# Half-weighted feed-forward, random-feature attention, half-weighted feed-forward, with per-sequence weight updates

A Trainium2 kernel in raw Bass, and a series of changes to it. Each change is traced through the code, then its result is given.

The kernel works on 8 chunks of 512 tokens, and `X` holds three slots per chunk: the input, the sum after the first feed-forward block, and the sum after attention. Every engine walks the same generator `plan`, acts on the stages that concern it, and meets the others through counting semaphores. DVE and POOL compute layer-norm statistics and residual sums, ACT evaluates Gelu and Exp and splits operands, and PE transposes and multiplies into eight PSUM banks, four of them in `quad`. SP sends sixteen normalised token rows per sequence through `token_rows`, from which DVE and POOL build the updated feed-forward weights. Attention adds a constant to the normalised input in `xa` and a matching `vs` to the weights, so that the biases come out of the products themselves.

## The inputs

The reference program's inputs, by name, type and shape:

~~~text
L0_attn_x: float32 [4, 1024, 128]
L0_attn_Wq: float32 [128, 128]
L0_attn_bq: float32 [128]
L0_attn_Wk: float32 [128, 128]
L0_attn_bk: float32 [128]
L0_attn_Wv: float32 [128, 128]
L0_attn_bv: float32 [128]
L0_attn_Wo: float32 [128, 128]
L0_attn_bo: float32 [128]
L0_attn_R: float32 [8, 8]
L0_ffn_W1: float32 [512, 128]
L0_ffn_b1: float32 [512]
L0_ffn_W2: float32 [128, 512]
L0_ffn_b2: float32 [128]
L0_ffn_scale: float32 []
~~~

## The kernel

This version passes the check below.

~~~python
import numpy as np
from contextlib import ExitStack
import concourse.bass as bass
from concourse import mybir
ALU = mybir.AluOpType
ACT = mybir.ActivationFunctionType
AX = mybir.AxisListType
F32 = mybir.dt.float32
F32R = mybir.dt.float32r
P = 128
D = 128
H = 512
NB, SEQ = 4, 1024
HEADS, HD = 16, 8
TOK = 512
NT = TOK // P
CHUNKS = NB * SEQ // TOK
PER_B = SEQ // TOK
HB = H // P
LORA = 4
LN_EPS, Z_EPS = 1e-5, 1e-8
FC = 2 * CHUNKS
def plan(engine):
    yield "load", 0
    yield "stats", 0
    yield "norm", 0
    yield "rows", 0
    yield "stats", 1
    yield "turn", 0
    yield "norm", 1
    yield "w1", 0
    yield "w2", 0
    for s in range(3 * CHUNKS):
        yield "step", s
        if s < CHUNKS or s >= 2 * CHUNKS:
            f = s if s < CHUNKS else s - CHUNKS
            k = f % CHUNKS
            if f == CHUNKS + 1:
                yield "mix", (NB - 1, 0)
            if k < CHUNKS - 1:
                yield "turn", f + 1
            if k < CHUNKS - 2:
                yield "stats", f + 2
            yield "up", (f, 0)
            if f == CHUNKS + 1:
                yield "mix", (NB - 1, 1)
            if f < CHUNKS and f >= 2:
                yield "astats", f - 2
            yield "up", (f, 1)
            if f == CHUNKS + 1:
                yield "mix", (NB - 1, 2)
            if f < CHUNKS and f >= 3:
                yield "aturn", f - 3
            if k < CHUNKS - 2:
                yield "norm", f + 2
                if k % PER_B == 0:
                    yield "rows", (f + 2) // PER_B
            if f == 0:
                yield "constants", 0
                yield "split weights", 0
            if f == CHUNKS:
                yield "gram", CHUNKS - 1
            if k > 0:
                yield "down", (f - 1, 0)
            if f == CHUNKS:
                yield "qturn", CHUNKS - 1
            if f == CHUNKS + 1:
                yield "mix", (NB - 1, 3)
            yield "up", (f, 2)
            if k % PER_B == 1 and k < CHUNKS - 1:
                yield "w1", (f + 1) // PER_B
                yield "w2", (f + 1) // PER_B
            yield "up", (f, 3)
            if f < CHUNKS and f >= 2:
                yield "anorm", f - 2
            if k > 0:
                yield "down", (f - 1, 1)
                yield "down", (f - 1, 2)
                yield "down", (f - 1, 3)
            if f == CHUNKS + 1:
                yield "o", CHUNKS - 2
                yield "o", CHUNKS - 1
            if f == FC - 1:
                for n in range(NT):
                    yield "down", (f, n)
        else:
            a = s - CHUNKS
            b = a // PER_B - 1
            mixing = a % PER_B == 1 and a >= 3
            if a in (CHUNKS - 3, CHUNKS - 2):
                yield "stats", a + 3
            if a < 2:
                yield "astats", a + CHUNKS - 2
            yield "qk", (a, 0)
            yield "qk", (a, 1)
            if mixing:
                yield "mix", (b, 0)
            if a < 3:
                yield "aturn", a + CHUNKS - 3
            yield "feat", (a, 0)
            if a > 0:
                yield "exp", (a - 1, 1)
                yield "z", a - 1
            if a in (CHUNKS - 3, CHUNKS - 2):
                yield "norm", a + 3
                if a == CHUNKS - 3:
                    yield "rows", NB
            if a == 0:
                for m in range(NT):
                    yield "down", (CHUNKS - 1, m)
            yield "qk", (a, 2)
            if mixing:
                yield "mix", (b, 1)
            if a < 2:
                yield "anorm", a + CHUNKS - 2
            yield "qk", (a, 3)
            if mixing:
                yield "mix", (b, 2)
            yield "feat", (a, 1)
            yield "exp", (a, 0)
            if a > 0:
                yield "gram", a - 1
            if mixing:
                yield "mix", (b, 3)
            if a > 0:
                yield "qturn", a - 1
            if mixing:
                yield "o", a - 3
                yield "o", a - 2
            if a == CHUNKS - 2:
                yield "turn", CHUNKS
            if a == CHUNKS - 1:
                yield "w1", NB
                yield "w2", NB
                yield "exp", (a, 1)
                yield "z", a
def stats(dve, i, x, bst, mv, veps, s_bst, s_mv, s_veps, s_rstd, s_xn):
    if i >= 2:
        dve.wait_ge(s_rstd, i - 1)
        dve.wait_ge(s_xn, i - 1)
    for n in range(NT):
        ins = dve.bn_stats(bst[:, i % 2, n], x[:, n])
    ins.then_inc(s_bst, 1)
    dve.wait_ge(s_bst, i + 1)
    for n in range(NT):
        ins = dve.bn_aggr(mv[:, i % 2, n], bst[:, i % 2, n])
    ins.then_inc(s_mv, 1)
    dve.wait_ge(s_mv, i + 1)
    dve.tensor_scalar(veps[:, i % 2], mv[:, i % 2, :, 1], LN_EPS, None, ALU.add).then_inc(s_veps, 1)
def build(nc, x, w1t_in, w2t_in, wa_in, cols_in, rows_in, r_in, out, token_rows):
    ctx = ExitStack()
    with ctx:
        def sb(name, shape, dt=F32):
            return ctx.enter_context(nc.sbuf_tensor(name, shape, dt))
        def sem(name):
            return ctx.enter_context(nc.semaphore(name))
        X = sb("X", [P, 3 * CHUNKS, NT, D])
        bst = sb("bst", [P, 2, NT, 6])
        mv = sb("mv", [P, 2, NT, 2])
        veps = sb("veps", [P, 2, NT])
        rstd = sb("rstd", [P, 2, NT])
        mhalf = sb("mhalf", [P, NT])
        table = sb("table", [P, 1])
        xn = sb("xn", [P, 2, NT, D])
        xh = sb("xh", [P, 2, TOK], F32R)
        xl = sb("xl", [P, 2, TOK], F32R)
        abst = sb("abst", [P, 2, NT, 6])
        amv = sb("amv", [P, 2, NT, 2])
        aveps = sb("aveps", [P, 2, NT])
        arstd = sb("arstd", [P, 2, NT])
        amr = sb("amr", [P, 2, NT])
        anmr = sb("anmr", [P, 2, NT])
        xa = sb("xa", [P, CHUNKS, NT, D])
        xah = sb("xah", [P, CHUNKS, TOK], F32R)
        xal = sb("xal", [P, CHUNKS, TOK], F32R)
        gl = sb("gl", [P, 2, HB, TOK])
        w1t = sb("w1t", [P, H])
        w2n = sb("w2n", [P, HB, D])
        w2t = sb("w2t", [P, HB, D])
        ev = sb("ev", [P, 2 * LORA, D])
        od = sb("od", [P, 2 * LORA])
        scl = sb("scl", [P, 2 * LORA])
        w1r = sb("w1r", [P, LORA, D])
        w1h = sb("w1h", [P, 2, H], F32R)
        w1l = sb("w1l", [P, 2, H], F32R)
        w2m = sb("w2m", [P, LORA, D])
        w2e = sb("w2e", [P, 2, HB, D])
        cols = sb("cols", [P, HB + 3])
        rows = sb("rows", [P, 2 * D + 1])
        b2h = sb("b2h", [P, D])
        ident = sb("ident", [P, P])
        bd = sb("bd", [P, HEADS, HD])
        rrep = sb("rrep", [P, HD])
        irbd = sb("irbd", [P, 2, P])
        wa = sb("wa", [P, 4, D])
        wsum = sb("wsum", [P, 3])
        vd = sb("vd", [P, 3])
        vs = sb("vs", [P, 3])
        wb = sb("wb", [P, 3, D])
        wv2 = sb("wv2", [P, D])
        wah = sb("wah", [P, TOK], F32R)
        wal = sb("wal", [P, TOK], F32R)
        sq = sb("sq", [P, 2, 4, P])
        s8 = sb("s8", [P, 2, 4 * HEADS])
        ex = sb("ex", [P, 2, 4, P])
        qk = sb("qk", [P, 2, NT, 2, P])
        zs = sb("zs", [P, 2, NT * HEADS])
        zr = sb("zr", [P, NT, HEADS])
        qn = sb("qn", [P, 2, NT, P])
        qt = sb("qt", [P, 4, TOK])
        gs = sb("gs", [P, D])
        gt = sb("gt", [P, D])
        kvm = sb("kvm", [P, D])
        kvt = sb("kvt", [P, D])
        mo = sb("mo", [P, D])
        def bank(name):
            return ctx.enter_context(nc.psum_tensor(name, [P, TOK], F32))
        ps_t = bank("ps_t")
        quad = ctx.enter_context(nc.psum_tensor("quad", [P, NT, TOK], F32))
        ps_h = [quad[:, 0], quad[:, 1]]
        ps_y = [quad[:, 2], quad[:, 3]]
        ps_g, ps_r, ps_m = bank("ps_g"), bank("ps_r"), bank("ps_m")
        ps_o = [ps_t] * (CHUNKS - 4) + [ps_m] * 3 + [ps_r]
        ld_x = [sem(f"ld_x{c}") for c in range(CHUNKS)]
        ld_w1, ld_w2, ld_cols, ld_rows, ld_wa, ld_r = [sem(f"ld_{n}") for n in ("w1", "w2", "cols", "rows", "wa", "r")]
        k_exp, k_sel, k_zero, k_id, k_bd0, k_bd1, k_bd = [sem(f"k_{n}") for n in ("exp", "sel", "zero", "id", "bd0", "bd1", "bd")]
        k_scl, k_b2h, k_w2t, k_rbd, k_wsum, k_vd = [sem(f"k_{n}") for n in ("scl", "b2h", "w2t", "rbd", "wsum", "vd")]
        k_vs, k_wb, k_war, k_wv, k_wah, k_wal, k_wv2 = [sem(f"k_{n}") for n in ("vs", "wb", "war", "wv", "wah", "wal", "wv2")]
        s_bst, s_mv, s_veps, s_rstd, s_xn, s_xt, s_hi, s_lo, s_xb = [
            sem(f"s_{n}") for n in ("bst", "mv", "veps", "rstd", "xn", "xt", "hi", "lo", "xb")]
        s_u, s_gelu, s_d = sem("s_u"), sem("s_gelu"), sem("s_d")
        s_x1, s_x3 = sem("s_x1"), sem("s_x3")
        s_rows, s_ev = sem("s_rows"), sem("s_ev")
        s_od, s_w1r, s_w1h, s_w1, s_w2m, s_w2 = [sem(f"s_{n}") for n in ("od", "w1r", "w1h", "w1", "w2m", "w2")]
        a_bst, a_mv, a_veps, a_rstd, a_mr, a_nmr, a_xn, a_xt, a_hi, a_lo, a_xb = [
            sem(f"a_{n}") for n in ("bst", "mv", "veps", "rstd", "mr", "nmr", "xn", "xt", "hi", "lo", "xb")]
        s_qk = sem("s_qk")
        s_sq, s_red, s_sub, s_exp = [sem(f"s_{n}") for n in ("sq", "red", "sub", "exp")]
        s_zs, s_ze, s_zr, s_qn, s_qt, s_qte, s_g, s_o, s_x2 = [
            sem(f"s_{n}") for n in ("zs", "ze", "zr", "qn", "qt", "qte", "g", "o", "x2")]
        m_gs, m_gtp, m_gt, m_kv, m_kvm, m_ktp, m_kt, m_mp, m_mo = [
            sem(f"m_{n}") for n in ("gs", "gtp", "gt", "kv", "kvm", "ktp", "kt", "mp", "mo")]
        s_out = sem("s_out")
        def chunk_of(t, c):
            flat = t.rearrange("b s d -> (b s) d")
            return flat[c * TOK:(c + 1) * TOK, :].rearrange("(n p) d -> p n d", p=P)
        def wait(eng, s, n):
            if n > 0:
                eng.wait_ge(s, n)
        def xslot(f):
            return f if f < CHUNKS else f + CHUNKS
        def halves(p, which):
            return quad[:, 2 * p:2 * p + 2, :].rearrange("p n (k w d) -> p w (n k) d", k=2, w=2)[:, which]
        def flat(t):
            return t.rearrange("p n d -> p (n d)")
        def heads(t):
            return t.rearrange("p n (h d) -> p n h d", h=HEADS)
        block = ctx.enter_context(nc.Block())
        @block.sync
        def _(sp):
            sp.dma_start(X[:, 0], chunk_of(x, 0)).then_inc(ld_x[0], 16)
            sp.dma_start(rows[:], rows_in.partition_broadcast(P)).then_inc(ld_rows, 16)
            sp.dma_start(X[:, 1], chunk_of(x, 1)).then_inc(ld_x[1], 16)
            sp.dma_start(wa[:], wa_in).then_inc(ld_wa, 16)
            sp.dma_start(X[:, 2], chunk_of(x, 2)).then_inc(ld_x[2], 16)
            for stage, i in plan("sp"):
                if stage == "rows":
                    sp.wait_ge(s_xn, PER_B * i + 1)
                    sp.dma_start(token_rows[i], xn[1:1 + 4 * LORA, 0, 0, :]).then_inc(s_rows, 16)
                    sp.wait_ge(s_rows, 16 * (i + 1))
                    wait(sp, s_w1r, LORA * i)
                    wait(sp, s_w2m, i)
                    even = token_rows[i].rearrange("(n two) d -> two n d", two=2)[0]
                    sp.dma_start(ev[:], even.partition_broadcast(P)).then_inc(s_ev, 16)
                    if i == 0:
                        for c in range(3, CHUNKS):
                            sp.dma_start(X[:, c], chunk_of(x, c)).then_inc(ld_x[c], 16)
                if stage == "down" and i[0] >= CHUNKS and i[1] == NT - 1:
                    c = i[0] - CHUNKS
                    parts = 2 if c == CHUNKS - 1 else 1
                    for h in range(parts):
                        tiles = slice(NT // parts * h, NT // parts * (h + 1))
                        sp.wait_ge(s_x3, c + h + 1)
                        sp.dma_start(chunk_of(out, c)[:, tiles], X[:, xslot(i[0]), tiles]).then_inc(s_out, 16)
            sp.wait_ge(s_out, 16 * (CHUNKS + 1))
        @block.gpsimd
        def _(pool):
            pool.memset(mhalf[:], -0.5).then_inc(k_exp, 1)
            pool.memset(ident[:], 0.0).then_inc(k_zero, 1)
            pool.wait_ge(k_zero, 1)
            pool.affine_select(out=ident[:], in_=ident[:], compare_op=ALU.not_equal, fill=1.0, base=0,
                               pattern=[[-1, P]], channel_multiplier=1).then_inc(k_id, 1)
            pool.memset(irbd[:, 0], 0.0).then_inc(k_zero, 1)
            pool.wait_ge(k_zero, 2)
            pool.affine_select(out=irbd[:, 0], in_=irbd[:, 0], compare_op=ALU.not_equal, fill=1.0, base=0,
                               pattern=[[-1, P]], channel_multiplier=1).then_inc(k_id, 1)
            pool.memset(bd[:], 1.0).then_inc(k_bd0, 1)
            pool.wait_ge(k_bd0, 1)
            pool.affine_select(out=bd[:], in_=bd[:], compare_op=ALU.is_ge, fill=0.0, base=0,
                               pattern=[[-HD, HEADS], [0, HD]], channel_multiplier=1).then_inc(k_bd1, 1)
            pool.wait_ge(k_bd1, 1)
            pool.affine_select(out=bd[:], in_=bd[:], compare_op=ALU.is_ge, fill=0.0, base=HD - 1,
                               pattern=[[HD, HEADS], [0, HD]], channel_multiplier=-1).then_inc(k_bd, 1)
            for stage, i in plan("pool"):
                if stage == "stats":
                    pool.wait_ge(s_veps, i + 1)
                    if i == 0:
                        pool.wait_ge(k_exp, 1)
                    wait(pool, s_xn, i - 1)
                    pool.tensor_tensor(rstd[:, i % 2], veps[:, i % 2], mhalf[:], ALU.pow).then_inc(s_rstd, 1)
                if stage == "astats":
                    pool.wait_ge(a_veps, i + 1)
                    wait(pool, a_xn, i - 1)
                    pool.tensor_tensor(arstd[:, i % 2], aveps[:, i % 2], mhalf[:], ALU.pow).then_inc(a_rstd, 1)
                if stage == "norm":
                    pool.wait_ge(s_xn, i + 1)
                    if i == 0:
                        pool.wait_ge(k_b2h, 1)
                    pool.tensor_tensor(X[:, xslot(i)], X[:, xslot(i)], b2h[:].unsqueeze(1).to_broadcast([P, NT, D]),
                                       ALU.add).then_inc(s_xb, 1)
                if stage == "anorm":
                    pool.wait_ge(a_xn, i + 1)
                    pool.tensor_tensor(X[:, CHUNKS + i], X[:, CHUNKS + i],
                                       rows[:, D:2 * D].unsqueeze(1).to_broadcast([P, NT, D]), ALU.add).then_inc(a_xb, 1)
                if stage == "w2":
                    pool.wait_ge(s_ev, 16 * (i + 1))
                    pool.wait_ge(s_od, i + 1)
                    wait(pool, s_w2, i)
                    pool.tensor_tensor(w2m[:], ev[:, LORA:2 * LORA],
                                       od[:, LORA:2 * LORA].unsqueeze(2).to_broadcast([P, LORA, D]),
                                       ALU.mult).then_inc(s_w2m, 1)
                    pool.wait_ge(s_w2m, i + 1)
                    if i == 0:
                        pool.wait_ge(k_w2t, 1)
                    wait(pool, s_d, NT * PER_B * (i - 1))
                    pool.tensor_tensor(w2e[:, i % 2], flat(w2m[:]).rearrange("p (o k) -> p k o", k=HB),
                                       w2t[:], ALU.add).then_inc(s_w2, 1)
                if stage == "z":
                    pool.wait_ge(s_zr, i + 1)
                    wait(pool, s_qt, i - 1)
                    pool.tensor_tensor(heads(qn[:, i % 2]), heads(qk[:, i % 2, :, 0, :]),
                                       zr[:].unsqueeze(3).to_broadcast([P, NT, HEADS, HD]),
                                       ALU.mult).then_inc(s_qn, 1)
        @block.scalar
        def _(act):
            act.dma_start(w1t[:], w1t_in).then_inc(ld_w1, 16)
            act.dma_start(w2n[:], w2t_in).then_inc(ld_w2, 16)
            act.dma_start(cols[:], cols_in).then_inc(ld_cols, 16)
            act.dma_start(rrep[:], r_in.partition_broadcast(HEADS)).then_inc(ld_r, 16)
            act.wait_ge(k_exp, 1)
            act.activation(table[:], mhalf[:, 0:1], ACT.Gelu)
            for stage, i in plan("act"):
                if stage == "load":
                    act.wait_ge(ld_w2, 16)
                    act.activation(flat(w2t[:]), flat(w2n[:]), ACT.Copy, scale=0.5).then_inc(k_w2t, 1)
                if stage == "split weights":
                    act.wait_ge(k_war, 1)
                    act.activation(wah[:], ps_r[:], ACT.Copy).then_inc(k_wah, 1)
                if stage == "turn":
                    act.wait_ge(s_xt, i + 1)
                    wait(act, s_u, HB * (i - 1))
                    act.activation(xh[:, i % 2], ps_t[:], ACT.Copy).then_inc(s_hi, 1)
                if stage == "aturn":
                    act.wait_ge(a_xt, i + 1)
                    act.activation(xah[:, i], ps_m[:], ACT.Copy).then_inc(a_hi, 1)
                if stage == "anorm":
                    act.wait_ge(a_nmr, i + 1)
                    for n in range(NT):
                        ins = act.activation(xa[:, i, n], X[:, CHUNKS + i, n], ACT.Identity,
                                             bias=anmr[:, i % 2, n:n + 1], scale=arstd[:, i % 2, n:n + 1])
                    ins.then_inc(a_xn, 1)
                if stage == "up":
                    f, j = i
                    act.wait_ge(s_u, HB * f + j + 1)
                    if j == 0:
                        wait(act, s_d, NT * (f - 1))
                        if f == 0:
                            act.wait_ge(ld_cols, 16)
                    act.activation(gl[:, f % 2, j], ps_h[j % 2], ACT.Gelu, bias=cols[:, j:j + 1]).then_inc(s_gelu, 1)
                if stage == "feat":
                    a, p = i
                    act.wait_ge(s_qk, NT * a + 2 * p + 2)
                    wait(act, s_red, 2 * a + p - 1)
                    act.activation(sq[:, p], halves(p, 0), ACT.Square, scale=0.25).then_inc(s_sq, 1)
                if stage == "exp":
                    a, p = i
                    act.wait_ge(s_sub, 2 * a + p + 1)
                    if p == 0:
                        wait(act, s_g, a - 1)
                        wait(act, s_qn, a - 1)
                    act.activation(qk[:, a % 2, 2 * p:2 * p + 2].rearrange("p n k d -> p (n k) d"), ex[:, p],
                                   ACT.Exp).then_inc(s_exp, 1)
                if stage == "qturn":
                    act.wait_ge(s_qt, i + 1)
                    wait(act, s_o, i - 3)
                    act.activation(qt[:, i % 4], ps_r[:], ACT.Copy).then_inc(s_qte, 1)
                if stage == "gram" and i % PER_B == PER_B - 1:
                    b = i // PER_B
                    act.wait_ge(s_g, i + 1)
                    wait(act, m_gtp, b)
                    act.activation(gs[:], ps_g[:, 0:D], ACT.Copy).then_inc(m_gs, 1)
        @block.vector
        def _(dve):
            for stage, i in plan("dve"):
                if stage == "constants":
                    dve.wait_ge(k_bd, 1)
                    dve.wait_ge(ld_r, 16)
                    dve.scalar_tensor_tensor(out=irbd[:, 1].rearrange("p (h d) -> p h d", h=HEADS),
                                             in0=rrep[:].unsqueeze(1).to_broadcast([P, HEADS, HD]),
                                             scalar=float(HD) ** -0.5, in1=bd[:], op0=ALU.mult,
                                             op1=ALU.mult).then_inc(k_rbd, 1)
                    dve.wait_ge(ld_wa, 16)
                    dve.tensor_reduce(wsum[:], wa[:, 0:3], AX.X, ALU.add).then_inc(k_wsum, 1)
                    dve.wait_ge(k_wsum, 1)
                    dve.wait_ge(ld_cols, 16)
                    dve.tensor_tensor(vd[:], cols[:, HB:HB + 3], wsum[:], ALU.subtract).then_inc(k_vd, 1)
                    dve.wait_ge(k_vd, 1)
                    dve.tensor_scalar(vs[:], vd[:], 1.0 / D, None, ALU.mult).then_inc(k_vs, 1)
                    dve.wait_ge(k_vs, 1)
                    for k in range(3):
                        ins = dve.tensor_scalar(wb[:, k], wa[:, k], vs[:, k:k + 1], None, ALU.add)
                    ins.then_inc(k_wb, 1)
                if stage == "split weights":
                    dve.wait_ge(k_wah, 1)
                    dve.tensor_tensor(wal[:], ps_r[:], wah[:].bitcast(F32), ALU.subtract).then_inc(k_wal, 1)
                    dve.wait_ge(k_wv, 1)
                    dve.tensor_copy(wv2[:], ps_g[:, 0:D]).then_inc(k_wv2, 1)
                if stage == "stats":
                    if i < CHUNKS:
                        dve.wait_ge(ld_x[i], 16)
                    else:
                        dve.wait_ge(s_x2, i - CHUNKS + 1)
                    stats(dve, i, X[:, xslot(i)], bst, mv, veps, s_bst, s_mv, s_veps, s_rstd, s_xn)
                if stage == "norm":
                    dve.wait_ge(s_rstd, i + 1)
                    wait(dve, s_xt, i - 1)
                    wait(dve, s_rows, 16 * (i // PER_B))
                    for n in range(NT):
                        ins = dve.tensor_scalar(xn[:, i % 2, n], X[:, xslot(i), n], mv[:, i % 2, n, 0:1],
                                                rstd[:, i % 2, n:n + 1], ALU.subtract, ALU.mult)
                    ins.then_inc(s_xn, 1)
                    if i == 0:
                        dve.wait_ge(ld_rows, 16)
                        dve.tensor_scalar(b2h[:], rows[:, 0:D], 0.5, None, ALU.mult).then_inc(k_b2h, 1)
                        s = rows[:, 2 * D:2 * D + 1].to_broadcast([P, LORA])
                        dve.tensor_copy(scl[:, 0:LORA], s).then_inc(k_scl, 1)
                        dve.tensor_scalar(scl[:, LORA:], s, 0.5, None, ALU.mult).then_inc(k_scl, 1)
                if stage == "astats":
                    dve.wait_ge(s_x1, i + 1)
                    stats(dve, i, X[:, CHUNKS + i], abst, amv, aveps, a_bst, a_mv, a_veps, a_rstd, a_xn)
                if stage == "anorm":
                    dve.wait_ge(a_rstd, i + 1)
                    wait(dve, a_xn, i - 1)
                    dve.tensor_tensor(amr[:, i % 2], amv[:, i % 2, :, 0], arstd[:, i % 2], ALU.mult).then_inc(a_mr, 1)
                    dve.wait_ge(a_mr, i + 1)
                    dve.tensor_scalar(anmr[:, i % 2], amr[:, i % 2], -1.0, 1.0, ALU.mult, ALU.add).then_inc(a_nmr, 1)
                if stage == "turn":
                    dve.wait_ge(s_hi, i + 1)
                    wait(dve, s_u, HB * (i - 1))
                    dve.tensor_tensor(xl[:, i % 2], ps_t[:], xh[:, i % 2].bitcast(F32), ALU.subtract).then_inc(s_lo, 1)
                    if i % PER_B == 0:
                        w = i // PER_B
                        if w == 0:
                            dve.wait_ge(k_scl, 2)
                        wait(dve, s_w2m, w)
                        wait(dve, s_w1r, LORA * w)
                        dve.tensor_tensor(od[:], ps_t[:, 2:2 + 4 * LORA:2], scl[:], ALU.mult).then_inc(s_od, 1)
                if stage == "aturn":
                    dve.wait_ge(a_hi, i + 1)
                    dve.tensor_tensor(xal[:, i], ps_m[:], xah[:, i].bitcast(F32), ALU.subtract).then_inc(a_lo, 1)
                if stage == "w1":
                    dve.wait_ge(s_od, i + 1)
                    if i == 0:
                        dve.wait_ge(ld_w1, 16)
                        dve.wait_ge(k_sel, 1)
                    else:
                        dve.wait_ge(s_ev, 16 * (i + 1))
                        dve.wait_ge(s_w1, LORA * i)
                    even = ps_m[:].rearrange("p (j d) -> p j d", j=LORA) if i == 0 else ev
                    for j in range(LORA + 2):
                        if j < LORA:
                            dve.scalar_tensor_tensor(out=w1r[:, j], in0=even[:, j], scalar=od[:, j:j + 1],
                                                     in1=w1t[:, j * D:(j + 1) * D], op0=ALU.mult,
                                                     op1=ALU.add).then_inc(s_w1r, 1)
                        if 1 <= j <= LORA:
                            dve.wait_ge(s_w1r, LORA * i + j)
                            if j == 1:
                                wait(dve, s_u, HB * PER_B * (i - 1))
                            dve.tensor_copy(w1h[:, i % 2, (j - 1) * D:j * D], w1r[:, j - 1]).then_inc(s_w1h, 1)
                        if j >= 2:
                            blk = slice((j - 2) * D, (j - 1) * D)
                            dve.wait_ge(s_w1h, LORA * i + j - 1)
                            dve.tensor_tensor(w1l[:, i % 2, blk], w1r[:, j - 2], w1h[:, i % 2, blk].bitcast(F32),
                                              ALU.subtract).then_inc(s_w1, 1)
                if stage == "down" and i[1] == NT - 1:
                    f = i[0]
                    to = CHUNKS + f if f < CHUNKS else xslot(f)
                    dve.wait_ge(s_xb, f + 1)
                    parts = 2 if f == FC - 1 else 1
                    for h in range(parts):
                        tiles, part = NT // parts, TOK // parts
                        dve.wait_ge(s_d, NT * f + tiles * (h + 1))
                        dve.tensor_tensor(flat(X[:, to, tiles * h:tiles * (h + 1)]),
                                          (ps_g if h == 1 else ps_y[f % 2])[:, part * h:part * (h + 1)],
                                          flat(X[:, xslot(f), tiles * h:tiles * (h + 1)]), ALU.add).then_inc(
                            s_x1 if f < CHUNKS else s_x3, 1)
                if stage == "feat":
                    a, p = i
                    dve.wait_ge(s_sq, 2 * a + p + 1)
                    dve.tensor_reduce(s8[:, p], sq[:, p].rearrange("p u (h d) -> p (u h) d", h=HEADS),
                                      AX.X, ALU.add).then_inc(s_red, 1)
                    dve.wait_ge(s_red, 2 * a + p + 1)
                    wait(dve, s_exp, 2 * a + p - 1)
                    dve.tensor_tensor(heads(ex[:, p]), heads(halves(p, 1)),
                                      s8[:, p].rearrange("p (u h) -> p u h", u=4).unsqueeze(3).to_broadcast([P, 4, HEADS, HD]),
                                      ALU.subtract).then_inc(s_sub, 1)
                if stage == "z":
                    dve.wait_ge(s_exp, 2 * i + 2)
                    dve.tensor_reduce(zs[:, 0], heads(qk[:, i % 2, :, 0, :]), AX.X, ALU.add).then_inc(s_zs, 1)
                    dve.wait_ge(s_zs, i + 1)
                    dve.tensor_scalar(zs[:, 1], zs[:, 0], Z_EPS, None, ALU.add).then_inc(s_ze, 1)
                    dve.wait_ge(s_ze, i + 1)
                    wait(dve, s_qn, i)
                    dve.reciprocal(flat(zr[:]), zs[:, 1]).then_inc(s_zr, 1)
                if stage == "mix":
                    b, k = i
                    if k == 0:
                        dve.wait_ge(m_gtp, b + 1)
                        dve.tensor_copy(gt[:], ps_m[:, 0:D]).then_inc(m_gt, 1)
                    if k == 1:
                        dve.wait_ge(m_kv, b + 1)
                        dve.tensor_tensor(kvm[:], ps_m[:, D:2 * D], flat(bd[:]), ALU.mult).then_inc(m_kvm, 1)
                    if k == 2:
                        dve.wait_ge(m_ktp, b + 1)
                        dve.tensor_copy(kvt[:], ps_m[:, 2 * D:3 * D]).then_inc(m_kt, 1)
                    if k == 3:
                        dve.wait_ge(m_mp, b + 1)
                        wait(dve, s_o, PER_B * b)
                        dve.tensor_copy(mo[:], ps_m[:, 3 * D:4 * D]).then_inc(m_mo, 1)
                if stage == "o":
                    dve.wait_ge(s_o, i + 1)
                    dve.wait_ge(a_xb, i + 1)
                    dve.tensor_tensor(flat(X[:, 2 * CHUNKS + i]), ps_o[i][:], flat(X[:, CHUNKS + i]),
                                      ALU.add).then_inc(s_x2, 1)
        @block.tensor
        def _(pe):
            for stage, i in plan("pe"):
                if stage == "split weights":
                    pe.wait_ge(k_wb, 1)
                    pe.wait_ge(k_id, 2)
                    pe.wait_ge(k_rbd, 1)
                    for k in range(2):
                        ins = pe.matmul(ps_r[:, 2 * k * D:2 * (k + 1) * D], wb[:, k], flat(irbd[:]), start=True, stop=True)
                    ins.then_inc(k_war, 1)
                    pe.transpose(ps_g[:, 0:D], wb[:, 2], ident[:]).then_inc(k_wv, 1)
                if stage == "turn":
                    pe.wait_ge(s_xn, i + 1)
                    if i == 0:
                        pe.wait_ge(k_id, 1)
                    wait(pe, s_lo, i)
                    wait(pe, s_od, (i + 1) // PER_B)
                    if i == CHUNKS:
                        pe.wait_ge(s_x2, CHUNKS - 4)
                    for n in range(NT):
                        ins = pe.transpose(ps_t[:, n * P:(n + 1) * P], xn[:, i % 2, n], ident[:])
                    ins.then_inc(s_xt, 1)
                    if i == 0:
                        for j in range(LORA):
                            ins = pe.matmul(ps_m[:, j * D:(j + 1) * D], ident[:, 2 * j + 1:2 * j + 2].to_broadcast([P, P]),
                                            xn[:, 0, 0], start=True, stop=True)
                        ins.then_inc(k_sel, 1)
                if stage == "aturn":
                    pe.wait_ge(a_xn, i + 1)
                    wait(pe, a_lo, i)
                    if i == 0:
                        pe.wait_ge(s_w1r, LORA)
                    for n in range(NT):
                        ins = pe.transpose(ps_m[:, n * P:(n + 1) * P], xa[:, i, n], ident[:])
                    ins.then_inc(a_xt, 1)
                if stage == "up":
                    f, j = i
                    if j == 0:
                        pe.wait_ge(s_lo, f + 1)
                        if f == CHUNKS:
                            pe.wait_ge(s_sub, 2 * CHUNKS)
                    pe.wait_ge(s_w1, LORA * (f // PER_B) + j + 1)
                    wait(pe, s_gelu, HB * f + j - 1)
                    blk, w = slice(j * P, (j + 1) * P), f // PER_B % 2
                    pe.matmul(ps_h[j % 2], w1h[:, w, blk], xh[:, f % 2], start=True, stop=False)
                    pe.matmul(ps_h[j % 2], w1h[:, w, blk], xl[:, f % 2], start=False, stop=False)
                    pe.matmul(ps_h[j % 2], w1l[:, w, blk], xh[:, f % 2], start=False, stop=True).then_inc(s_u, 1)
                if stage == "down":
                    f, n = i
                    if n == 0:
                        pe.wait_ge(s_gelu, HB * (f + 1))
                        pe.wait_ge(s_w2, f // PER_B + 1)
                        wait(pe, s_x1, min(f - 1, CHUNKS))
                        wait(pe, s_x3, f - 1 - CHUNKS)
                    y = ps_g if f == FC - 1 and n >= NT // 2 else ps_y[f % 2]
                    for j in range(HB):
                        ins = pe.matmul(y[:, n * P:(n + 1) * P], gl[:, f % 2, j, n * P:(n + 1) * P], w2e[:, f // PER_B % 2, j],
                                        start=(j == 0), stop=(j == HB - 1))
                    ins.then_inc(s_d, 1)
                if stage == "qk":
                    a, n = i
                    if n == 0:
                        pe.wait_ge(a_lo, a + 1)
                        if a == 0:
                            pe.wait_ge(s_gelu, HB * CHUNKS)
                            pe.wait_ge(k_wal, 1)
                    if a == 0 and n >= 2:
                        pe.wait_ge(s_x1, CHUNKS - 1 + n - 2)
                    if n % 2 == 0:
                        wait(pe, s_sub, 2 * a + n // 2 - 1)
                    to = quad[:, n]
                    tile = slice(n * P, (n + 1) * P)
                    pe.matmul(to, xah[:, a, tile], wah[:], start=True, stop=False)
                    pe.matmul(to, xah[:, a, tile], wal[:], start=False, stop=False)
                    pe.matmul(to, xal[:, a, tile], wah[:], start=False, stop=True).then_inc(s_qk, 1)
                if stage == "qturn":
                    pe.wait_ge(s_qn, i + 1)
                    wait(pe, s_qte, i)
                    for n in range(NT):
                        ins = pe.transpose(ps_r[:, n * P:(n + 1) * P], qn[:, i % 2, n], ident[:])
                    ins.then_inc(s_qt, 1)
                if stage == "gram":
                    k = i % PER_B
                    pe.wait_ge(s_exp, 2 * i + 2)
                    if i == 0:
                        pe.wait_ge(k_wv2, 1)
                    if k == 0:
                        wait(pe, m_gs, i // PER_B)
                    for n in range(NT):
                        ins = pe.matmul(ps_g[:, 0:D], qk[:, i % 2, n, 1, :], xa[:, i, n],
                                        start=(k == 0 and n == 0), stop=(k == PER_B - 1 and n == NT - 1))
                    ins.then_inc(s_g, 1)
                if stage == "mix":
                    b, k = i
                    if k == 0:
                        pe.wait_ge(m_gs, b + 1)
                        pe.wait_ge(a_lo, CHUNKS)
                        if b == NB - 1:
                            pe.wait_ge(s_x2, PER_B * b)
                        pe.transpose(ps_m[:, 0:D], gs[:], ident[:]).then_inc(m_gtp, 1)
                    if k == 1:
                        pe.wait_ge(m_gt, b + 1)
                        pe.matmul(ps_m[:, D:2 * D], gt[:], wv2[:], start=True, stop=True).then_inc(m_kv, 1)
                    if k == 2:
                        pe.wait_ge(m_kvm, b + 1)
                        pe.transpose(ps_m[:, 2 * D:3 * D], kvm[:], ident[:]).then_inc(m_ktp, 1)
                    if k == 3:
                        pe.wait_ge(m_kt, b + 1)
                        pe.matmul(ps_m[:, 3 * D:4 * D], kvt[:], wa[:, 3], start=True, stop=True).then_inc(m_mp, 1)
                if stage == "o":
                    pe.wait_ge(m_mo, i // PER_B + 1)
                    pe.wait_ge(s_qte, i + 1)
                    wait(pe, s_x2, i)
                    for n in range(NT):
                        ins = pe.matmul(ps_o[i][:, n * P:(n + 1) * P], qt[:, i % 4, n * P:(n + 1) * P], mo[:],
                                        start=True, stop=True)
                    ins.then_inc(s_o, 1)
def kernel(**inputs):
    import numpy as _np
    import concourse.bacc as _bacc
    from concourse import mybir as _mybir
    from concourse.bass_utils import run_bass_kernel_spmd as _run
    x, wq, bq, wk, bk, wv, bv, wo, bo, r = [_np.asarray(inputs["L0_attn_" + n]) for n in (
        "x", "Wq", "bq", "Wk", "bk", "Wv", "bv", "Wo", "bo", "R")]
    w1, b1, w2, b2, scale = [_np.asarray(inputs["L0_ffn_" + n]) for n in ("W1", "b1", "W2", "b2", "scale")]
    laid_out = {
        "x": x,
        "w1t": w1.T,
        "w2t": w2.T.reshape(HB, P, D).transpose(1, 0, 2),
        "wa": _np.stack([wq, wk, wv, wo.T], axis=1),
        "cols": _np.concatenate([b1.reshape(HB, P), _np.stack([bq, bk, bv])]).T,
        "rows": _np.concatenate([b2, bo, scale.reshape(1)]),
        "r": r,
    }
    nc = _bacc.Bacc("TRN2", target_bir_lowering=False, num_devices=1)
    arrays, args = {}, []
    for name, a in laid_out.items():
        a = _np.ascontiguousarray(a)
        arrays[f"in_{name}_dram"] = a
        args.append(nc.dram_tensor(f"in_{name}_dram", a.shape, _mybir.dt.from_np(a.dtype), kind="ExternalInput").ap())
    args.append(nc.dram_tensor("out_0_dram", (NB, SEQ, D), _mybir.dt.float32, kind="ExternalOutput").ap())
    args.append(nc.dram_tensor("token_rows", (2 * NB, 4 * LORA, D), _mybir.dt.float32, kind="Internal").ap())
    build(nc, *args)
    result = _run(nc, [arrays], core_ids=[0])
    return result.results[0]["out_0_dram"]
~~~

## The check

Each version is built for the chip and then run in the instruction-level simulator with its race detector on. The run must end, and the outputs must be finite and agree with the reference within bounds. A version can fail by a data race (a PSUM bank conflict among them), a semaphore race, a deadlock, NaN or inf, wrong values, a read of memory that it has not written, or a refusal by the build. The simulator fills memory that was never written with NaN and refuses most reads of bytes that still belong to an earlier tile.

## Change 1, to the kernel above

~~~diff
--- before.py
+++ after.py
@@ -19,6 +19,7 @@
 HB = H // P
 LORA = 4
 LN_EPS, Z_EPS = 1e-5, 1e-8
+SHIFT = 0.125
 FC = 2 * CHUNKS
 def plan(engine):
     yield "load", 0
@@ -306,20 +307,20 @@
                     pool.wait_ge(s_veps, i + 1)
                     if i == 0:
                         pool.wait_ge(k_exp, 1)
-                    wait(pool, s_xn, i - 1)
+                    wait(pool, s_xn, NT * (i - 1))
                     pool.tensor_tensor(rstd[:, i % 2], veps[:, i % 2], mhalf[:], ALU.pow).then_inc(s_rstd, 1)
                 if stage == "astats":
                     pool.wait_ge(a_veps, i + 1)
-                    wait(pool, a_xn, i - 1)
+                    wait(pool, a_xn, NT * (i - 1))
                     pool.tensor_tensor(arstd[:, i % 2], aveps[:, i % 2], mhalf[:], ALU.pow).then_inc(a_rstd, 1)
                 if stage == "norm":
-                    pool.wait_ge(s_xn, i + 1)
+                    pool.wait_ge(s_xn, NT * (i + 1))
                     if i == 0:
                         pool.wait_ge(k_b2h, 1)
                     pool.tensor_tensor(X[:, xslot(i)], X[:, xslot(i)], b2h[:].unsqueeze(1).to_broadcast([P, NT, D]),
                                        ALU.add).then_inc(s_xb, 1)
                 if stage == "anorm":
-                    pool.wait_ge(a_xn, i + 1)
+                    pool.wait_ge(a_xn, NT * (i + 1))
                     pool.tensor_tensor(X[:, CHUNKS + i], X[:, CHUNKS + i],
                                        rows[:, D:2 * D].unsqueeze(1).to_broadcast([P, NT, D]), ALU.add).then_inc(a_xb, 1)
                 if stage == "w2":
@@ -366,9 +367,8 @@
                 if stage == "anorm":
                     act.wait_ge(a_nmr, i + 1)
                     for n in range(NT):
-                        ins = act.activation(xa[:, i, n], X[:, CHUNKS + i, n], ACT.Identity,
-                                             bias=anmr[:, i % 2, n:n + 1], scale=arstd[:, i % 2, n:n + 1])
-                    ins.then_inc(a_xn, 1)
+                        act.activation(xa[:, i, n], X[:, CHUNKS + i, n], ACT.Identity, bias=anmr[:, i % 2, n:n + 1],
+                                       scale=arstd[:, i % 2, n:n + 1]).then_inc(a_xn, 1)
                 if stage == "up":
                     f, j = i
                     act.wait_ge(s_u, HB * f + j + 1)
@@ -413,9 +413,10 @@
                     dve.tensor_reduce(wsum[:], wa[:, 0:3], AX.X, ALU.add).then_inc(k_wsum, 1)
                     dve.wait_ge(k_wsum, 1)
                     dve.wait_ge(ld_cols, 16)
-                    dve.tensor_tensor(vd[:], cols[:, HB:HB + 3], wsum[:], ALU.subtract).then_inc(k_vd, 1)
+                    dve.scalar_tensor_tensor(out=vd[:], in0=wsum[:], scalar=-SHIFT, in1=cols[:, HB:HB + 3],
+                                             op0=ALU.mult, op1=ALU.add).then_inc(k_vd, 1)
                     dve.wait_ge(k_vd, 1)
-                    dve.tensor_scalar(vs[:], vd[:], 1.0 / D, None, ALU.mult).then_inc(k_vs, 1)
+                    dve.tensor_scalar(vs[:], vd[:], 1.0 / (D * SHIFT), None, ALU.mult).then_inc(k_vs, 1)
                     dve.wait_ge(k_vs, 1)
                     for k in range(3):
                         ins = dve.tensor_scalar(wb[:, k], wa[:, k], vs[:, k:k + 1], None, ALU.add)
@@ -436,9 +437,8 @@
                     wait(dve, s_xt, i - 1)
                     wait(dve, s_rows, 16 * (i // PER_B))
                     for n in range(NT):
-                        ins = dve.tensor_scalar(xn[:, i % 2, n], X[:, xslot(i), n], mv[:, i % 2, n, 0:1],
-                                                rstd[:, i % 2, n:n + 1], ALU.subtract, ALU.mult)
-                    ins.then_inc(s_xn, 1)
+                        dve.tensor_scalar(xn[:, i % 2, n], X[:, xslot(i), n], mv[:, i % 2, n, 0:1],
+                                          rstd[:, i % 2, n:n + 1], ALU.subtract, ALU.mult).then_inc(s_xn, 1)
                     if i == 0:
                         dve.wait_ge(ld_rows, 16)
                         dve.tensor_scalar(b2h[:], rows[:, 0:D], 0.5, None, ALU.mult).then_inc(k_b2h, 1)
@@ -450,10 +450,10 @@
                     stats(dve, i, X[:, CHUNKS + i], abst, amv, aveps, a_bst, a_mv, a_veps, a_rstd, a_xn)
                 if stage == "anorm":
                     dve.wait_ge(a_rstd, i + 1)
-                    wait(dve, a_xn, i - 1)
+                    wait(dve, a_xn, NT * (i - 1))
                     dve.tensor_tensor(amr[:, i % 2], amv[:, i % 2, :, 0], arstd[:, i % 2], ALU.mult).then_inc(a_mr, 1)
                     dve.wait_ge(a_mr, i + 1)
-                    dve.tensor_scalar(anmr[:, i % 2], amr[:, i % 2], -1.0, 1.0, ALU.mult, ALU.add).then_inc(a_nmr, 1)
+                    dve.tensor_scalar(anmr[:, i % 2], amr[:, i % 2], -1.0, SHIFT, ALU.mult, ALU.add).then_inc(a_nmr, 1)
                 if stage == "turn":
                     dve.wait_ge(s_hi, i + 1)
                     wait(dve, s_u, HB * (i - 1))
@@ -554,7 +554,6 @@
                     ins.then_inc(k_war, 1)
                     pe.transpose(ps_g[:, 0:D], wb[:, 2], ident[:]).then_inc(k_wv, 1)
                 if stage == "turn":
-                    pe.wait_ge(s_xn, i + 1)
                     if i == 0:
                         pe.wait_ge(k_id, 1)
                     wait(pe, s_lo, i)
@@ -562,6 +561,7 @@
                     if i == CHUNKS:
                         pe.wait_ge(s_x2, CHUNKS - 4)
                     for n in range(NT):
+                        pe.wait_ge(s_xn, NT * i + n + 1)
                         ins = pe.transpose(ps_t[:, n * P:(n + 1) * P], xn[:, i % 2, n], ident[:])
                     ins.then_inc(s_xt, 1)
                     if i == 0:
@@ -570,11 +570,11 @@
                                             xn[:, 0, 0], start=True, stop=True)
                         ins.then_inc(k_sel, 1)
                 if stage == "aturn":
-                    pe.wait_ge(a_xn, i + 1)
                     wait(pe, a_lo, i)
                     if i == 0:
                         pe.wait_ge(s_w1r, LORA)
                     for n in range(NT):
+                        pe.wait_ge(a_xn, NT * i + n + 1)
                         ins = pe.transpose(ps_m[:, n * P:(n + 1) * P], xa[:, i, n], ident[:])
                     ins.then_inc(a_xt, 1)
                 if stage == "up":
~~~

The change signals s_xn and a_xn once per tile, rescales several waits on them, makes the transposes wait per tile, and replaces the 1.0 in anmr by SHIFT with matching vd and vs. Two things are to be checked: whether the sp "rows" wait on s_xn covers the write of xn[1:1 + 4 * LORA, 0, 0, :], and whether stats overwrites each mv slot only after its last reader finishes.

DVE now raises `s_xn` after each tile, so tile n of chunk c is increment 4c + n + 1. The line `sp.wait_ge(s_xn, PER_B * i + 1)` is unchanged. For i = 2 it asks for 5, which tile 0 of chunk 1 supplies; tile 0 of chunk 4, whose rows are meant, is increment 17. SP's remaining conditions are `s_rows` at 32, `s_w1r` at 4 and `s_w2m` at 1, and "w1" 0 and "w2" 0 precede norm 2 in the plan.

Norm 2 writes `xn[:, 0, 0]` after `wait(dve, s_rows, 16 * (i // PER_B))`, which is 16, the count of the DMA for i = 0 alone. The DMA for i = 2 reads the same slot with nothing ordering it against that write: a data race on `xn`.

For `mv`, the plan yields `"turn", f + 1` ahead of `"stats", f + 2`, and turn 7 ahead of stats 8 and 9. That turn waits on `s_hi`, raised after `s_xt`, raised after all four tiles of its chunk. The `mv` readers have finished by then, so this place holds.

Verdict: it fails with a data race.

Result: the version failed with a data race.

~~~text
RaceCondition: Single-core race (core 0)
WRITE(xn) without proper synchronization with prior op READ(xn) that updates s_rows to 48, but this WRITE only waited on s_rows >= 16. The prior op is SDMA packets on HWDGE queue of SP (qSPDynamicHW) engines 0,1,2,3,4,5,6,7,8,9,10,11,12,13,14,15 (#14 on engine 0).
Prior Instruction I-73 :  SP DMACopy wait:S[s_xn]>=5 out=[dt.float32@token_rows_set+4096:[[128, 16], [1, 128]]] in=[dt.float32@xn_set+1024:[[1024, 16], [1, 128]]] queue=qSPDynamicHW mode=Copy oob_is_err=True cce_op=AluOpType.bypass single_packet=False ant_dge_precooked=True  update:S[s_rows]+=16
[cut]
~~~

## Change 2, to the kernel above

~~~diff
--- before.py
+++ after.py
@@ -19,6 +19,7 @@
 HB = H // P
 LORA = 4
 LN_EPS, Z_EPS = 1e-5, 1e-8
+SHIFT = 0.125
 FC = 2 * CHUNKS
 def plan(engine):
     yield "load", 0
@@ -413,9 +414,10 @@
                     dve.tensor_reduce(wsum[:], wa[:, 0:3], AX.X, ALU.add).then_inc(k_wsum, 1)
                     dve.wait_ge(k_wsum, 1)
                     dve.wait_ge(ld_cols, 16)
-                    dve.tensor_tensor(vd[:], cols[:, HB:HB + 3], wsum[:], ALU.subtract).then_inc(k_vd, 1)
+                    dve.scalar_tensor_tensor(out=vd[:], in0=wsum[:], scalar=-SHIFT, in1=cols[:, HB:HB + 3],
+                                             op0=ALU.mult, op1=ALU.add).then_inc(k_vd, 1)
                     dve.wait_ge(k_vd, 1)
-                    dve.tensor_scalar(vs[:], vd[:], 1.0 / D, None, ALU.mult).then_inc(k_vs, 1)
+                    dve.tensor_scalar(vs[:], vd[:], 1.0 / (D * SHIFT), None, ALU.mult).then_inc(k_vs, 1)
                     dve.wait_ge(k_vs, 1)
                     for k in range(3):
                         ins = dve.tensor_scalar(wb[:, k], wa[:, k], vs[:, k:k + 1], None, ALU.add)
@@ -453,7 +455,7 @@
                     wait(dve, a_xn, i - 1)
                     dve.tensor_tensor(amr[:, i % 2], amv[:, i % 2, :, 0], arstd[:, i % 2], ALU.mult).then_inc(a_mr, 1)
                     dve.wait_ge(a_mr, i + 1)
-                    dve.tensor_scalar(anmr[:, i % 2], amr[:, i % 2], -1.0, 1.0, ALU.mult, ALU.add).then_inc(a_nmr, 1)
+                    dve.tensor_scalar(anmr[:, i % 2], amr[:, i % 2], -1.0, SHIFT, ALU.mult, ALU.add).then_inc(a_nmr, 1)
                 if stage == "turn":
                     dve.wait_ge(s_hi, i + 1)
                     wait(dve, s_u, HB * (i - 1))
~~~

The change replaces the constant 1.0 added in anmr by SHIFT, and computes vd and vs with SHIFT through a scalar_tensor_tensor and a new divisor. Two things are to be checked: whether the scalar_tensor_tensor yields the biases in cols minus SHIFT times wsum, and whether xa multiplied by wb reproduces each bias in both the qk products and the gram path through wv2.

The `scalar_tensor_tensor` takes `in0=wsum[:]`, multiplies it by -0.125 and adds `cols[:, HB:HB + 3]`. `wsum` holds the row sums of `wa[:, 0:3]`, one output row per partition, and the three columns hold bq, bk and bv for the same partitions. The waits on `k_wsum` and `ld_cols` stand ahead of it. So `vd` is b - 0.125 · wsum.

D * SHIFT is 16, so `vs` is (b - 0.125 · wsum) / 16, and `wb` is each weight plus `vs`. `anmr` is 0.125 - mean · rstd, so `xa` is the normalised value plus 0.125, and the normalised part sums to zero over 128 features. The product is xn·w + 0.125 · wsum + 128 · 0.125 · vs. The last term is b - 0.125 · wsum, which leaves xn·w + b.

`wah` plus `wal` is `wb[:, 0]` and `wb[:, 1]` multiplied by `irbd`, which acts after the bias is in. `gram` sums key features times `xa`, and `wv2` is the transpose of `wb[:, 2]`, so each token brings its feature times xn·wv + bv. Both paths carry the exact bias.

Verdict: it passes the check.

Result: the version passed the check.

## Change 3, on top of change 2

~~~diff
--- before.py
+++ after.py
@@ -138,7 +138,7 @@
 def stats(dve, i, x, bst, mv, veps, s_bst, s_mv, s_veps, s_rstd, s_xn):
     if i >= 2:
         dve.wait_ge(s_rstd, i - 1)
-        dve.wait_ge(s_xn, i - 1)
+        dve.wait_ge(s_xn, NT * (i - 1))
     for n in range(NT):
         ins = dve.bn_stats(bst[:, i % 2, n], x[:, n])
     ins.then_inc(s_bst, 1)
@@ -266,7 +266,7 @@
             sp.dma_start(X[:, 2], chunk_of(x, 2)).then_inc(ld_x[2], 16)
             for stage, i in plan("sp"):
                 if stage == "rows":
-                    sp.wait_ge(s_xn, PER_B * i + 1)
+                    sp.wait_ge(s_xn, NT * PER_B * i + 1)
                     sp.dma_start(token_rows[i], xn[1:1 + 4 * LORA, 0, 0, :]).then_inc(s_rows, 16)
                     sp.wait_ge(s_rows, 16 * (i + 1))
                     wait(sp, s_w1r, LORA * i)
@@ -307,20 +307,20 @@
                     pool.wait_ge(s_veps, i + 1)
                     if i == 0:
                         pool.wait_ge(k_exp, 1)
-                    wait(pool, s_xn, i - 1)
+                    wait(pool, s_xn, NT * (i - 1))
                     pool.tensor_tensor(rstd[:, i % 2], veps[:, i % 2], mhalf[:], ALU.pow).then_inc(s_rstd, 1)
                 if stage == "astats":
                     pool.wait_ge(a_veps, i + 1)
-                    wait(pool, a_xn, i - 1)
+                    wait(pool, a_xn, NT * (i - 1))
                     pool.tensor_tensor(arstd[:, i % 2], aveps[:, i % 2], mhalf[:], ALU.pow).then_inc(a_rstd, 1)
                 if stage == "norm":
-                    pool.wait_ge(s_xn, i + 1)
+                    pool.wait_ge(s_xn, NT * (i + 1))
                     if i == 0:
                         pool.wait_ge(k_b2h, 1)
                     pool.tensor_tensor(X[:, xslot(i)], X[:, xslot(i)], b2h[:].unsqueeze(1).to_broadcast([P, NT, D]),
                                        ALU.add).then_inc(s_xb, 1)
                 if stage == "anorm":
-                    pool.wait_ge(a_xn, i + 1)
+                    pool.wait_ge(a_xn, NT * (i + 1))
                     pool.tensor_tensor(X[:, CHUNKS + i], X[:, CHUNKS + i],
                                        rows[:, D:2 * D].unsqueeze(1).to_broadcast([P, NT, D]), ALU.add).then_inc(a_xb, 1)
                 if stage == "w2":
@@ -367,9 +367,8 @@
                 if stage == "anorm":
                     act.wait_ge(a_nmr, i + 1)
                     for n in range(NT):
-                        ins = act.activation(xa[:, i, n], X[:, CHUNKS + i, n], ACT.Identity,
-                                             bias=anmr[:, i % 2, n:n + 1], scale=arstd[:, i % 2, n:n + 1])
-                    ins.then_inc(a_xn, 1)
+                        act.activation(xa[:, i, n], X[:, CHUNKS + i, n], ACT.Identity, bias=anmr[:, i % 2, n:n + 1],
+                                       scale=arstd[:, i % 2, n:n + 1]).then_inc(a_xn, 1)
                 if stage == "up":
                     f, j = i
                     act.wait_ge(s_u, HB * f + j + 1)
@@ -438,9 +437,8 @@
                     wait(dve, s_xt, i - 1)
                     wait(dve, s_rows, 16 * (i // PER_B))
                     for n in range(NT):
-                        ins = dve.tensor_scalar(xn[:, i % 2, n], X[:, xslot(i), n], mv[:, i % 2, n, 0:1],
-                                                rstd[:, i % 2, n:n + 1], ALU.subtract, ALU.mult)
-                    ins.then_inc(s_xn, 1)
+                        dve.tensor_scalar(xn[:, i % 2, n], X[:, xslot(i), n], mv[:, i % 2, n, 0:1],
+                                          rstd[:, i % 2, n:n + 1], ALU.subtract, ALU.mult).then_inc(s_xn, 1)
                     if i == 0:
                         dve.wait_ge(ld_rows, 16)
                         dve.tensor_scalar(b2h[:], rows[:, 0:D], 0.5, None, ALU.mult).then_inc(k_b2h, 1)
@@ -455,7 +453,7 @@
                     wait(dve, a_xn, i - 1)
                     dve.tensor_tensor(amr[:, i % 2], amv[:, i % 2, :, 0], arstd[:, i % 2], ALU.mult).then_inc(a_mr, 1)
                     dve.wait_ge(a_mr, i + 1)
-                    dve.tensor_scalar(anmr[:, i % 2], amr[:, i % 2], -1.0, SHIFT, ALU.mult, ALU.add).then_inc(a_nmr, 1)
+                    dve.tensor_scalar(anmr[:, i % 2], amr[:, i % 2], -1.0, 1.0, ALU.mult, ALU.add).then_inc(a_nmr, 1)
                 if stage == "turn":
                     dve.wait_ge(s_hi, i + 1)
                     wait(dve, s_u, HB * (i - 1))
@@ -556,7 +554,6 @@
                     ins.then_inc(k_war, 1)
                     pe.transpose(ps_g[:, 0:D], wb[:, 2], ident[:]).then_inc(k_wv, 1)
                 if stage == "turn":
-                    pe.wait_ge(s_xn, i + 1)
                     if i == 0:
                         pe.wait_ge(k_id, 1)
                     wait(pe, s_lo, i)
@@ -564,6 +561,7 @@
                     if i == CHUNKS:
                         pe.wait_ge(s_x2, CHUNKS - 4)
                     for n in range(NT):
+                        pe.wait_ge(s_xn, NT * i + n + 1)
                         ins = pe.transpose(ps_t[:, n * P:(n + 1) * P], xn[:, i % 2, n], ident[:])
                     ins.then_inc(s_xt, 1)
                     if i == 0:
@@ -572,11 +570,11 @@
                                             xn[:, 0, 0], start=True, stop=True)
                         ins.then_inc(k_sel, 1)
                 if stage == "aturn":
-                    pe.wait_ge(a_xn, i + 1)
                     wait(pe, a_lo, i)
                     if i == 0:
                         pe.wait_ge(s_w1r, LORA)
                     for n in range(NT):
+                        pe.wait_ge(a_xn, NT * i + n + 1)
                         ins = pe.transpose(ps_m[:, n * P:(n + 1) * P], xa[:, i, n], ident[:])
                     ins.then_inc(a_xt, 1)
                 if stage == "up":
~~~

The change signals s_xn and a_xn once per tile, rescales waits on them, makes the transposes wait per tile, and sets the constant in anmr to 1.0. Two things are to be checked: whether DVE overwrites amr and anmr only after ACT has finished with that slot, counting a_xn per tile, and whether the constant in anmr is the one that vd and vs assume.

ACT now raises `a_xn` four times per chunk and reads `anmr[:, i % 2, n:n + 1]` in all four activations. DVE's `wait(dve, a_xn, i - 1)` asks for 1 at i = 2, one tile of chunk 0. The plan, however, yields "astats" i before "anorm" i, and there DVE calls `stats` with `a_xn` as its `s_xn`. Its line `dve.wait_ge(s_xn, NT * (i - 1))` asks for 4 at i = 2, and in general covers every tile through chunk i - 2, the last user of the slot. ACT began those tiles only after `a_nmr`, so `amr` had been read too. The overwrites are ordered.

`anmr` now adds 1.0, so `xa` is xn + 1. `vd` is still b - 0.125 · wsum, and `vs` is `vd` divided by D * SHIFT = 16. With the sum of xn equal to zero, the product with `wb` is xn·w + wsum + 128 · vs. Since 128 / 16 is 8, the last term is 8b - wsum. The result is xn·w + 8b: queries, keys and values carry eight times their bias, and the output is wrong.

Verdict: it gives wrong values.

Result: the version gave wrong values.

~~~text
output 0 (4, 1024, 128): relative error 9.481e-01 (under 2e-2 is asked for); farthest at (0, 87, 17): 158.91749572753906 for 27.441736221313477
~~~

## Change 4, on top of change 2

~~~diff
--- before.py
+++ after.py
@@ -138,7 +138,7 @@
 def stats(dve, i, x, bst, mv, veps, s_bst, s_mv, s_veps, s_rstd, s_xn):
     if i >= 2:
         dve.wait_ge(s_rstd, i - 1)
-        dve.wait_ge(s_xn, i - 1)
+        dve.wait_ge(s_xn, NT * (i - 1))
     for n in range(NT):
         ins = dve.bn_stats(bst[:, i % 2, n], x[:, n])
     ins.then_inc(s_bst, 1)
@@ -266,7 +266,7 @@
             sp.dma_start(X[:, 2], chunk_of(x, 2)).then_inc(ld_x[2], 16)
             for stage, i in plan("sp"):
                 if stage == "rows":
-                    sp.wait_ge(s_xn, PER_B * i + 1)
+                    sp.wait_ge(s_xn, NT * PER_B * i + 1)
                     sp.dma_start(token_rows[i], xn[1:1 + 4 * LORA, 0, 0, :]).then_inc(s_rows, 16)
                     sp.wait_ge(s_rows, 16 * (i + 1))
                     wait(sp, s_w1r, LORA * i)
@@ -307,20 +307,20 @@
                     pool.wait_ge(s_veps, i + 1)
                     if i == 0:
                         pool.wait_ge(k_exp, 1)
-                    wait(pool, s_xn, i - 1)
+                    wait(pool, s_xn, NT * (i - 1))
                     pool.tensor_tensor(rstd[:, i % 2], veps[:, i % 2], mhalf[:], ALU.pow).then_inc(s_rstd, 1)
                 if stage == "astats":
                     pool.wait_ge(a_veps, i + 1)
-                    wait(pool, a_xn, i - 1)
+                    wait(pool, a_xn, NT * (i - 1))
                     pool.tensor_tensor(arstd[:, i % 2], aveps[:, i % 2], mhalf[:], ALU.pow).then_inc(a_rstd, 1)
                 if stage == "norm":
-                    pool.wait_ge(s_xn, i + 1)
+                    pool.wait_ge(s_xn, NT * (i + 1))
                     if i == 0:
                         pool.wait_ge(k_b2h, 1)
                     pool.tensor_tensor(X[:, xslot(i)], X[:, xslot(i)], b2h[:].unsqueeze(1).to_broadcast([P, NT, D]),
                                        ALU.add).then_inc(s_xb, 1)
                 if stage == "anorm":
-                    pool.wait_ge(a_xn, i + 1)
+                    pool.wait_ge(a_xn, NT * (i + 1))
                     pool.tensor_tensor(X[:, CHUNKS + i], X[:, CHUNKS + i],
                                        rows[:, D:2 * D].unsqueeze(1).to_broadcast([P, NT, D]), ALU.add).then_inc(a_xb, 1)
                 if stage == "w2":
@@ -367,9 +367,8 @@
                 if stage == "anorm":
                     act.wait_ge(a_nmr, i + 1)
                     for n in range(NT):
-                        ins = act.activation(xa[:, i, n], X[:, CHUNKS + i, n], ACT.Identity,
-                                             bias=anmr[:, i % 2, n:n + 1], scale=arstd[:, i % 2, n:n + 1])
-                    ins.then_inc(a_xn, 1)
+                        act.activation(xa[:, i, n], X[:, CHUNKS + i, n], ACT.Identity, bias=anmr[:, i % 2, n:n + 1],
+                                       scale=arstd[:, i % 2, n:n + 1]).then_inc(a_xn, 1)
                 if stage == "up":
                     f, j = i
                     act.wait_ge(s_u, HB * f + j + 1)
@@ -438,9 +437,8 @@
                     wait(dve, s_xt, i - 1)
                     wait(dve, s_rows, 16 * (i // PER_B))
                     for n in range(NT):
-                        ins = dve.tensor_scalar(xn[:, i % 2, n], X[:, xslot(i), n], mv[:, i % 2, n, 0:1],
-                                                rstd[:, i % 2, n:n + 1], ALU.subtract, ALU.mult)
-                    ins.then_inc(s_xn, 1)
+                        dve.tensor_scalar(xn[:, i % 2, n], X[:, xslot(i), n], mv[:, i % 2, n, 0:1],
+                                          rstd[:, i % 2, n:n + 1], ALU.subtract, ALU.mult).then_inc(s_xn, 1)
                     if i == 0:
                         dve.wait_ge(ld_rows, 16)
                         dve.tensor_scalar(b2h[:], rows[:, 0:D], 0.5, None, ALU.mult).then_inc(k_b2h, 1)
@@ -452,7 +450,7 @@
                     stats(dve, i, X[:, CHUNKS + i], abst, amv, aveps, a_bst, a_mv, a_veps, a_rstd, a_xn)
                 if stage == "anorm":
                     dve.wait_ge(a_rstd, i + 1)
-                    wait(dve, a_xn, i - 1)
+                    wait(dve, a_xn, NT * (i - 1))
                     dve.tensor_tensor(amr[:, i % 2], amv[:, i % 2, :, 0], arstd[:, i % 2], ALU.mult).then_inc(a_mr, 1)
                     dve.wait_ge(a_mr, i + 1)
                     dve.tensor_scalar(anmr[:, i % 2], amr[:, i % 2], -1.0, SHIFT, ALU.mult, ALU.add).then_inc(a_nmr, 1)
@@ -556,7 +554,6 @@
                     ins.then_inc(k_war, 1)
                     pe.transpose(ps_g[:, 0:D], wb[:, 2], ident[:]).then_inc(k_wv, 1)
                 if stage == "turn":
-                    pe.wait_ge(s_xn, i + 1)
                     if i == 0:
                         pe.wait_ge(k_id, 1)
                     wait(pe, s_lo, i)
@@ -564,6 +561,7 @@
                     if i == CHUNKS:
                         pe.wait_ge(s_x2, CHUNKS - 4)
                     for n in range(NT):
+                        pe.wait_ge(s_xn, NT * i + n + 1)
                         ins = pe.transpose(ps_t[:, n * P:(n + 1) * P], xn[:, i % 2, n], ident[:])
                     ins.then_inc(s_xt, 1)
                     if i == 0:
@@ -572,11 +570,11 @@
                                             xn[:, 0, 0], start=True, stop=True)
                         ins.then_inc(k_sel, 1)
                 if stage == "aturn":
-                    pe.wait_ge(a_xn, i + 1)
                     wait(pe, a_lo, i)
                     if i == 0:
                         pe.wait_ge(s_w1r, LORA)
                     for n in range(NT):
+                        pe.wait_ge(a_xn, NT * i + n + 1)
                         ins = pe.transpose(ps_m[:, n * P:(n + 1) * P], xa[:, i, n], ident[:])
                     ins.then_inc(a_xt, 1)
                 if stage == "up":
~~~

The change signals s_xn and a_xn after each tile instead of each chunk, rescales waits on them by NT, and makes each transpose in "turn" and "aturn" wait for its own tile. Two things are to be checked: whether every wait on s_xn and a_xn counts tiles and covers the data it guards, and whether the "rows" wait covers the bytes of xn sent to token_rows.

Tile n of chunk c is now increment 4c + n + 1, since the Trainium skill's page "PSUM — Partial Sum Buffer" makes the ScalarE and VectorE queues strict FIFO. `stats`, POOL's "stats" and "astats" and DVE's "anorm" wait for `NT * (i - 1)`, all tiles of chunk i - 2, the last user of the slot they overwrite. POOL's "norm" and "anorm", which change `X` in place, wait for `NT * (i + 1)`, after all four reads of chunk i. PE waits for `NT * i + n + 1` right before transposing tile n, in "turn" and "aturn" alike. `gram` reads `xa[:, i, n]` later on PE, after "aturn" i has waited for 4i + 4. Each count covers its data.

SP waits for `NT * PER_B * i + 1`, which is 8i + 1: tile 0 of chunk 2i. The DMA reads partitions 1 to 16 of slot 0, tile 0, part of what that increment finished. The next write of those bytes is norm 2i + 2, whose `wait(dve, s_rows, 16 * (i // PER_B))` asks for 16(i + 1), this DMA's full count. The bytes are covered on both sides.

Verdict: it passes the check.

Result: the version passed the check.

## Change 5, on top of change 4

~~~diff
--- before.py
+++ after.py
@@ -570,11 +570,11 @@
                                             xn[:, 0, 0], start=True, stop=True)
                         ins.then_inc(k_sel, 1)
                 if stage == "aturn":
+                    pe.wait_ge(a_xn, i + 1)
                     wait(pe, a_lo, i)
                     if i == 0:
                         pe.wait_ge(s_w1r, LORA)
                     for n in range(NT):
-                        pe.wait_ge(a_xn, NT * i + n + 1)
                         ins = pe.transpose(ps_m[:, n * P:(n + 1) * P], xa[:, i, n], ident[:])
                     ins.then_inc(a_xt, 1)
                 if stage == "up":
~~~

The change replaces the per-tile waits on a_xn in the PE's "aturn" by one wait for i + 1 ahead of the transposes. Two things are to be checked: whether gram's reads of xa[:, i, n] are ordered after ACT's writes of them, and whether the new wait guarantees that all NT tiles of xa[:, i] are written before the transposes read them.

`gram` waits with `pe.wait_ge(s_exp, 2 * i + 2)`, a count that ACT reaches in "exp" (i, 1). The plan places "anorm" i ahead of that stage, and the Trainium skill's page "PSUM — Partial Sum Buffer" calls the ScalarE queue strict FIFO. The reads of `xa[:, i, n]` in `gram` follow ACT's writes.

In "anorm" ACT raises `a_xn` after each of NT = 4 tiles, so chunk 0 takes it from 0 to 4. For i = 0 the new `pe.wait_ge(a_xn, i + 1)` asks for 1, which the write of `xa[:, 0, 0]` supplies. The transpose of n = 1 reads `xa[:, 0, 1]`, which is increment 2.

PE's remaining waits in that stage are `wait(pe, a_lo, i)`, which is empty at 0, and `s_w1r`, which DVE raises. The stage before it, "up" (3, 1), waited for `s_gelu` at 12, reached by ACT's "up" (2, 3), which precedes "anorm" 0. So PE may transpose tile 1 of chunk 0 while ACT is still writing it: a data race on `xa`.

Verdict: it fails with a data race.

Result: the version failed with a data race.

~~~text
RaceCondition: Single-core race (core 0)
READ(xa) without proper synchronization with prior op WRITE(xa) which is Activation instruction #25, but this READ is only synchronized with Activation instructions through #24.
Prior Instruction I-389 : ACT Activation out=[dt.float32@xa_set+128:[[4096, 128], [1, 128]]] in=[dt.float32@X_set+4224:[[12288, 128], [1, 128]], dt.float32@anmr_set+1:[[8, 128], [1, 1]], dt.float32@arstd_set+1:[[8, 128], [1, 1]], 0] func=ActivationFunctionType.Identity  update:S[a_xn]++1
Current Instruction I-1904 :  PE Matmult out=[dt.float32@ps_m_set+128:[[512, 128], [1, 128]]] in=[dt.float32@ident_set:[[128, 128], [1, 128]], dt.float32@xa_set+128:[[4096, 128], [1, 128]]] start_tensor_calc=True stop_tensor_calc=True is_transpose=True tile_size=(128, 128) tile_position=(0, 0) 
  F
~~~
